# A change to a kernel

A Trainium2 kernel in raw Bass. Each change is traced through the code before it is run; then its result is given, and at the end why.

## The kernel

This version passes the check below. Parts that the changes do not touch are left out, as marked.

~~~python
import concourse.bass as bass
from concourse import mybir
from contextlib import ExitStack
def conv_attn_ssm_moe(nc, x, xT, dw1, pw1, b1, dw2, pw2, b2, gamma, w_zdt, w_xbc, conv_w, conv_b,
                      dt_bias, a_log, d_skip, gnorm_w, norm_w, w_outT, routerT, w1T, w3T, w2T, out):
    fp32, bf16, f32r = mybir.dt.float32, mybir.dt.bfloat16, mybir.dt.float32r
    ALU, ACT, AX = mybir.AluOpType, mybir.ActivationFunctionType, mybir.AxisListType
    P = 128
    TILES = x.shape[0] // P
    NT = 8
    SEQ = NT * P
    C = x.shape[1]
    H, HD, NS = 8, 32, 32
    DI = H * HD
    TAPS = 4
    LAG = 6
    ATANH = [1.0, 0.33333157962211934, 0.20012429465084794, 0.1398064909942622, 0.14087686162896493]
    E, TOP = 8, 2
    HID = w1T.shape[2]
    HC = [(P * k, min(P, HID - P * k)) for k in range(-(-HID // P))]
    TOKENS = TILES * P
    REGION = TOKENS + P
    SLOTS = TOP * TILES + E
    ROW = C + 2
    GROUP = 4
    DIGITS = GROUP + 2
    PAD = TOP * TOKENS
    LN_EPS, RMS_EPS, FLT_EPS = 1e-5, 1e-5, 1.1920928955078125e-07
    ctx = ExitStack()
    with ctx:
        def sb(name, shape, dt=fp32):
            return ctx.enter_context(nc.sbuf_tensor(name, shape, dt))
        def ps(name, shape, dt=fp32):
            return ctx.enter_context(nc.psum_tensor(name, shape, dt))
        def sem(name):
            return ctx.enter_context(nc.semaphore(name))
        ident = sb("ident", [P, P])
        identb = sb("identb", [P, P], bf16)
        tri = sb("tri", [P, P])
        ones = sb("ones", [P, P])
        HP = P // 2
# ... lines 42 to 53 left out
        XT, X = sb("XT", [P, SEQ]), sb("X", [P, NT, C])
        QH, QL = sb("QH", [P, 2, SEQ], f32r), sb("QL", [P, 2, SEQ], f32r)
        V = sb("V", [P, NT, C])
        PR, PT = sb("PR", [P, SEQ]), sb("PT", [P, SEQ])
        NM, RS, RG = sb("NM", [P, NT]), sb("RS", [P, NT]), sb("RG", [P, NT])
        TA = sb("TA", [P, NT, C])
        BN = sb("BN", [P, NT, 6])
        MV = sb("MV", [P, NT, 2])
        st = sb("st", [P, 7, 4])
        XN = sb("XN", [P, 2, C])
        TR = sb("TR", [P, NT, C])
        XNT = sb("XNT", [P, 2 * P])
        XBC = sb("XBC", [P, 3, TAPS - 1 + SEQ])
        CV, TH = sb("CV", [P, 3, 2 * P]), sb("TH", [P, 3, 2 * P])
        SX = sb("SX", [P, 2, 3, 2 * P])
        CTP = sb("CTP", [P, 2, 2 * P])
        TZ = sb("TZ", [P, 2, DI])
        SZ = sb("SZ", [P, 3, 2, DI])
        dts = sb("dts", [P, 10, 2, H])
        DT = sb("DT", [P, 2, 2, H])
        CT = sb("CT", [P, 2, 2, H])
        ECUM, ETOT, DEC = (sb(n, [P, 2, 2, H]) for n in ("ECUM", "ETOT", "DEC"))
        R1 = sb("R1", [P, 2, H])
        C3 = sb("C3", [P, 3, 2, H], bf16)
        R1b = sb("R1b", [P, 2, H])
        CT3, NCT3 = sb("CT3", [P, 2, P], bf16), sb("NCT3", [P, 2, 2, P], bf16)
        XDT = sb("XDT", [P, 2, DI + HD])
        XW, YO, Y2 = (sb(n, [P, DI]) for n in ("XW", "YO", "Y2"))
        YG = sb("YG", [P, DI])
        BNAT, GT = sb("BNAT", [P, P]), sb("GT", [P, P])
        ED, M = sb("ED", [P, H, P]), sb("M", [P, H, P])
        ST, STE = sb("ST", [P, DI]), sb("STE", [P, DI])
        SQ, SS = sb("SQ", [P, DI]), sb("SS", [P, 1])
        RY = sb("RY", [P, 2, 2])
        YT = sb("YT", [P, 2, P])
# ... lines 89 to 91 left out
        XA = sb("XA", [P, TOP, NT, ROW])
        VT = sb("VT", [P, NT * P])
        rT = sb("rT", [P, E])
        LG, PB, OHS, SA, PM = (sb(n, [P, NT, E]) for n in ("LG", "PB", "OHS", "SA", "PM"))
        OH = sb("OH", [P, TOP, NT, E])
        M8 = sb("M8", [P, NT, 8])
        IX = sb("IX", [P, NT, 8], mybir.dt.uint32)
        IXF = sb("IXF", [P, NT, TOP])
        r8 = sb("r8", [P, 6, NT])
        PCT = sb("PCT", [P, 2, NT, E])
        OFF = sb("OFF", [P, NT + 1, E])
        iota8, ebase = sb("iota8", [P, E]), sb("ebase", [P, E])
        TOK = sb("TOK", [P, NT])
        SLF = sb("SLF", [P, TOP, NT])
        SL = sb("SL", [P, TOP, NT], mybir.dt.uint32)
        ZT = XA[:].rearrange("p a t c -> p (a t) c")
        ZI = sb("ZI", [P, E], mybir.dt.uint32)
        pidx = sb("pidx", [P, 1])
        NTE, CTE = sb("NTE", [P, E]), sb("CTE", [P, E])
        NTI = sb("NTI", [P, E], mybir.dt.int32)
        itile = sb("itile", [P, SLOTS])
        GE = SX[:].rearrange("p a m t -> p (a m t)")[:, 0:SLOTS * E].rearrange("p (t e) -> p t e", e=E)
        TB = sb("TB", [P, 3, SLOTS])
        EXPERT = sb("EXPERT", [P, SLOTS + DIGITS])
        DIGS = sb("DIGS", [P, SLOTS + 1])
        TBI = sb("TBI", [P, 2, SLOTS + 1], mybir.dt.int32)
        W1, W3 = sb("W1", [P, E * HID]), sb("W3", [P, E * HID])
        W2 = sb("W2", [P, E, len(HC), C])
        GX = sb("GX", [P, GROUP, ROW])
        GXT = TA[:, 0:2, :]
        SH = XT[:, 0:2 * HID].rearrange("p (a h) -> p a h", a=2)
        HH = X[:].rearrange("p t c -> p (t c)")[:, 0:2 * HID].rearrange("p (a h) -> p a h", a=2)
        HT = V[:].rearrange("p t c -> p (t c)")[:, 0:2 * len(HC) * P].rearrange("p (a k t) -> p a k t", a=2, t=P)
        YE = sb("YE", [P, GROUP, C])
        DIX = sb("DIX", [P, GROUP, 1], mybir.dt.uint32)
        GATE = sb("GATE", [P, GROUP, 1])
        xg = nc.dram_tensor("rows_by_expert", [E * REGION + E * P, ROW], fp32, kind="Internal").ap()
        zt = nc.dram_tensor("padding_rows", [E * P, ROW], fp32, kind="Internal").ap()
        yg = nc.dram_tensor("results_by_choice", [PAD + 2 * E * P, C], fp32, kind="Internal").ap()
        pX, pY = ps("pX", [P, 2 * 512]), ps("pY", [P, 2 * 512])
        pa, pb, pc, pd = (ps(n, [P, 512]) for n in ("pa", "pb", "pc", "pd"))
        S = {}
# ... lines 134 to 137 left out
        def s(name):
            if name not in S:
                S[name] = sem(name)
            return S[name]
        def upto(eng, name, base, c):
            if not isinstance(base, int):
                eng.wait_ge(s(name), base + c)
            elif base + c > 0:
                eng.wait_ge(s(name), min(base + c, TILES))
        def apart(eng):
            eng.sem_inc(s("apart"), 1)
        class Steps:
            def __init__(self, eng, name, base, c, tiles, per_tile):
                self.eng, self.sem, self.n = eng, s(name), 0
                self.start, self.total = base * per_tile + c * per_tile, tiles * per_tile
            def then(self, ins, last=False):
                self.n += 1
                assert self.n < self.total
                if last:
                    ins.then_inc(self.sem, self.total - self.n + 1)
                    self.n = self.total
                else:
                    ins.then_inc(self.sem, 1)
                self.eng.wait_ge(self.sem, self.start + self.n)
        def there(base, c):
            return not isinstance(base, int) or 0 <= base + c < TILES
        block = ctx.enter_context(nc.Block())
        def batches(eng, step):
            for i in range(TILES + 2 * NT - 1):
                step(i // NT * NT, i % NT)
        NLOAD = 2 + 3 + 2 + 3 + 3 + 2 + 1 + 1
        @block.sync
        def _(sp):
            def load(dst, src):
                sp.dma_start(dst, src).then_inc(s("loaded"), 16)
# ... lines 173 to 196 left out
            def load_expert(dst, src):
                sp.dma_start(dst, src).then_inc(s("experts_loaded"), 16)
# ... lines 199 to 205 left out
            def load_xT(n):
                sp.wait_ge(s("v_ps"), n * NT)
                sp.dma_start(XT[:], xT[n * P:n * P + P, :]).then_inc(s("xT_loaded"), 16)
# ... lines 209 to 223 left out
            def fetch(t, j):
                row = sp.value_load(TBI[0:1, 0, bass.ds(t + j, 1)], min_val=0, max_val=E * REGION + (E - 1) * P)
                if not (isinstance(t, int) and t == 0):
                    sp.wait_ge(s("gxt_ps"), t + j + 1 - GROUP)
                    sp.wait_ge(s("dix_ready"), t + j + 1 - GROUP)
                sp.dma_start(GX[:, j, :], xg[bass.ds(row, P), :]).then_inc(s(f"gx{j}_loaded"), 16)
# ... lines 230 to 236 left out
            def y_load(b):
                for c_ in range(TOP):
                    src = yg[bass.ds(b * NT * P + c_ * TOKENS, NT * P), :].rearrange("(t p) c -> p t c", p=P)
                    sp.dma_start(Y01[b % len(Y01)][c_], src).then_inc(s(f"y{b % len(Y01)}_loaded"), 16)
# ... lines 241 to 245 left out
        def _(pe):
            mm = nc.tensor.matmul
            def project_q(halves):
                for h in halves:
                    mm(pX[:, 512 * h:512 * h + 512], pw1s[:], XT[:, 512 * h:512 * h + 512], start=True, stop=True).then_inc(s("q_ps"), NT // 2)
            def project_v():
                for j in range(NT):
                    last = mm(pX[:, P * j:P * j + P], XT[:, P * j:P * j + P], pw2s[:], start=True, stop=True)
                last.then_inc(s("v_ps"), NT)
            def rows_of_x(base, grp):
                upto(pe, "xa_ready", base, 4 * grp - 12)
                for j in range(4):
                    last = nc.tensor.transpose(pc[:, P * j:P * j + P], XA[:, 0, 4 * grp + j, 0:C], ident[:])
                last.then_inc(s("vT_ps"), 4)
            def logits(base):
                upto(pe, "vT_ready", base, -NT)
                for j in range(NT):
                    last = mm(pc[:, 256 + E * j:256 + E * j + E], VT[:, P * j:P * j + P], rT[:], start=True, stop=True, skip_group_check=True)
                last.then_inc(s("logits_ps"), NT)
            def step(base, i):
# ... lines 266 to 294 left out
                if front_b:
# ... lines 296 to 299 left out
                    upto(pe, "yo_ready", base, k)
                    mm(pd[:, 0:DI + H], XNT[:, P:2 * P], wz[:], start=True, stop=True).then_inc(s("z_ps"), 1)
                if there(base, e):
                    upto(pe, "m_ready", base, e + 1)
# ... lines 304 to 318 left out
                if there(base, k):
                    upto(pe, "bc_ready", base, k + 1)
                    upto(pe, "t_ready", base, o)
                    for m in range(3):
                        last = nc.tensor.transpose(pa[:, P * m:P * m + P], SX[:, par, m, tk], ident[:])
                    mm(pa[:, 3 * P:4 * P], SX[:, par, 2, tk], CTP[:, par, tk], start=True, stop=True, skip_group_check=True).then_inc(s("xs_ready"), 1)
                if decays:
                    upto(pe, "c3_ready", base, d + 2)
                    upto(pe, "st_ready", base, k)
                    upto(pe, "yo_ready", base, k)
                    nc.tensor.transpose(pd[:, :].bitcast(bf16)[0:48, 0:P], C3[:].rearrange("p a b c -> p (a b c)"), identb[:]).then_inc(s("ct3_ps"), 2)
                if there(base, k):
                    upto(pe, "ct3_ready", base, k + 1)
                    upto(pe, "pt_act", base, o + 1)
                    if front_b:
                        upto(pe, "xbc2_evac", base, fb + 2)
                    if base == 0 and k == 0:
# ... lines 336 to 349 left out
                        last = nc.tensor.transpose(pb[:, P * m:P * m + P], YG[:, P * m:P * m + P], ident[:])
                    last.then_inc(s("yT_ps"), 1)
                if base == 0 and i == 3:
                    pe.wait_ge(s("setup"), 1)
                if front_a:
                    upto(pe, "xn_ready", base, fa + 2)
                    upto(pe, "y2_ready", base, e + 1)
                    for j in range(2):
                        last = nc.tensor.transpose(pc[:, P * j:P * j + P], XN[:, j, :], ident[:])
                    last.then_inc(s("xnT_ps"), 2)
                if routes:
                    upto(pe, "y2_ready", base, e + 1)
                    rows_of_x(base, 0)
# ... lines 363 to 369 left out
                    last.then_inc(s("o_ps"), 1)
                if there(base, e):
                    upto(pe, "yT_ready", base, e + 1)
                    for m in range(2):
                        last = mm(pb[:, 0:C], YT[:, m, :], wo[:, m, :], start=m == 0, stop=m == 1)
                    last.then_inc(s("out_ps"), 1)
                if i == 0 and there(base, 0):
                    upto(pe, "exp_ready", base, 1)
                    project_v()
                if i in (2, 4) and there(base, NT):
                    if i == 2:
                        pe.wait_ge(s("xT_loaded"), 16 * (base // NT + 2))
                    upto(pe, "exp_ready", base, i + 1)
# ... lines 383 to 429 left out
            def x_T(t, j):
                j, t = j % GROUP, t + j // GROUP * GROUP
                pe.wait_ge(s(f"gx{j}_loaded"), t * 4 + 16)
                nc.tensor.transpose(pa[:, 0:P], GX[:, j, 0:C], ident[:]).then_inc(s("gxt_ps"), 1)
            def experts_of(t):
                packed = pe.value_load(TBI[0:1, 1, bass.ds(t, 1)], min_val=0, max_val=E ** DIGITS - 1)
                return [packed // E ** j % E for j in range(DIGITS)]
            def hidden(n, par, expert, between):
                pe.wait_ge(s("gxt_ready"), n)
                cols = bass.ds(expert * HID, HID)
                mm(pX[:, 512 * par:512 * par + HID], GXT[:, par, :], W1[:, cols], start=True, stop=True).then_inc(s("h1_ps"), 1)
                between()
                mm(pY[:, 512 * par:512 * par + HID], GXT[:, par, :], W3[:, cols], start=True, stop=True).then_inc(s("h3_ps"), 1)
            def hidden_T(n, par):
                pe.wait_ge(s("hh_ready"), n)
                if not (isinstance(n, int) and n == 1):
                    pe.wait_ge(s("hT_ready"), n - 1)
                for k, (h0, hn) in enumerate(HC):
                    last = nc.tensor.transpose(pc[0:hn, P * k:P * k + P], HH[:, par, h0:h0 + hn], ident[:])
                last.then_inc(s("hT_ps"), 1)
            def result(n, par, expert):
                pe.wait_ge(s("hT_ready"), n)
                if not isinstance(n, int) or n > 2:
                    pe.wait_ge(s("ye_ready"), n - 2)
                for k, (h0, hn) in enumerate(HC):
                    last = mm((pd, pb)[par][:, 0:C], HT[0:hn, par, k, :], W2[0:hn, bass.ds(expert, 1), k, :], start=k == 0, stop=k == len(HC) - 1)
                last.then_inc(s("y_ps"), 1)
            def group(t):
                experts = experts_of(t)
                for j in range(GROUP):
                    def between():
                        if not (isinstance(t, int) and t + j == SLOTS - 1):
                            x_T(t, j + 1)
                        if not (isinstance(t, int) and t + j == 0):
                            hidden_T(t + j, (j - 1) % 2)
                    hidden(t + j + 1, j % 2, experts[2 + j], between)
                    if not (isinstance(t, int) and t + j < 2):
                        result(t + j - 1, j % 2, experts[j])
# ... lines 468 to 477 left out
        def _(act):
            A = nc.scalar.activation
# ... lines 480 to 482 left out
            def take_q(base, halves):
                for h in halves:
                    q = slice(512 * h, 512 * h + 512)
                    act.wait_ge(s("q_ps"), base + NT // 2 + NT // 2 * h)
                    A(QH[:, base // NT % 2, q], pX[:, q], ACT.Identity, bias=pcol[:, 2:3]).then_inc(s("qh_ready"), NT // 2)
            def step(base, i):
                o, k, e, d = i - 1, i - LAG, i - LAG - 1, i - 5
                fa, fb = i - 3, i - 4
                front_a, front_b = i % 2 == 1 and there(base, fa), i % 2 == 0 and there(base, fb)
                decays, routes = i % 2 == 1 and there(base, d), i == 0 and there(base, -2 * NT)
                dpar, kpar = (d // 2) % 2, (k // 2) % 2
                if front_b:
                    upto(act, "t2_ready", base, fb - 6)
                    for j in range(2):
                        last = A(TR[:, fb % NT + j, :], TA[:, fb % NT + j, :], ACT.Identity, bias=st[:, 5, j:j + 1], scale=st[:, 6, j:j + 1])
                    last.then_inc(s("tr_ready"), 2)
                if there(base, o):
                    upto(act, "pT_ps", base, o + 1)
                    upto(act, "o_ps", base, o)
                    A(PT[:], pY[:], ACT.Copy).then_inc(s("pt_act"), 1)
                if i % 2 == 0 and there(base, k):
                    upto(act, "sx_ready", base, k + 2)
                    A(CTP[0:NS, kpar, :], SX[NS:2 * NS, kpar, 2, :], ACT.Copy).then_inc(s("bc_ready"), 2)
                if front_a:
                    upto(act, "norm_ready", base, fa + 2)
                    upto(act, "xnT_ps", base, fa)
                    for j in range(2):
                        last = A(XN[:, j, :], TA[:, fa % NT + j, :], ACT.Identity, bias=st[:, 5, 2 + j:3 + j], scale=st[:, 4, 2 + j:3 + j])
                    last.then_inc(s("xn_ready"), 2)
                if front_b:
                    for j in range(2):
                        upto(act, "z_ps", base, fb + j + 1)
                        upto(act, "sz_ready", base, fb)
                        A(TZ[:, j, :], (pb, pd)[j][:, 0:DI], ACT.Tanh).then_inc(s("tz_ready"), 1)
                if decays:
                    upto(act, "cum1", base, d + 2)
                    A(ECUM[:, dpar], CT[:, 0], ACT.Exp)
                    A(ETOT[:, dpar], CT[:, 1], ACT.Exp).then_inc(s("ecum_ready"), 2)
                    upto(act, "dec_in", base, d + 2)
                    A(DEC[:, dpar], R1b[:], ACT.Exp).then_inc(s("dec_exp"), 2)
                if i == 1 and there(base, -2 * NT):
                    upto(act, "lsub_ready", base, -NT)
                    A(PB[:], LG[:], ACT.Exp).then_inc(s("pexp_ready"), NT)
                if there(base, i):
                    upto(act, "nm_ready", base, i + 1)
                    upto(act, "pT_ps", base, i)
                    upto(act, "rg_ready", base, i - 1)
                    A(PR[:], pX[:], ACT.Exp, bias=NM[:, i:i + 1], accum_out=RS[:, i:i + 1]).then_inc(s("exp_ready"), 1)
                if front_b:
                    upto(act, "nau_ready", base, fb + 2)
                    A(dts[:, 2], dts[:, 1], ACT.Exp).then_inc(s("enau_ready"), 2)
                if routes:
                    normed(base, 1)
                if there(base, k):
                    upto(act, "xs_ready", base, k + 1)
                    upto(act, "state_ps", base, k)
                    A(BNAT[:], pa[:, 2 * P:3 * P], ACT.Copy).then_inc(s("bnat_ready"), 1)
                    upto(act, "m_ready", base, k)
                    A(GT[:], pa[:, 3 * P:4 * P], ACT.Copy).then_inc(s("gT_ready"), 1)
                if decays:
                    upto(act, "ct3_ps", base, d + 2)
                    A(CT3[0:48, dpar, :], pd[:, :].bitcast(bf16)[0:48, 0:P], ACT.Copy)
                    A(NCT3[0:48, dpar], pd[:, :].bitcast(bf16)[0:48, None, 0:P].broadcast_to([48, 2, P]), ACT.Copy, scale=-1.0).then_inc(s("ct3_ready"), 2)
                if there(base, e):
                    upto(act, "yg_ready", base, e + 1)
                    upto(act, "sst_ready", base, e)
                    A(SQ[:], YG[:], ACT.Square, accum_out=SS[:]).then_inc(s("ss_ready"), 1)
                    upto(act, "yT_ps", base, e + 1)
                    A(YT[:].rearrange("p a b -> p (a b)"), pb[:, 0:DI], ACT.Copy).then_inc(s("yT_ready"), 1)
                if front_a:
                    upto(act, "xnT_ps", base, fa + 2)
                    A(XNT[:], pc[:, 0:2 * P], ACT.Copy).then_inc(s("xnT_ready"), 2)
                if routes:
                    rows_of_x(base, 0)
                if there(base, k):
                    upto(act, "d_ps", base, k + 1)
                    A(ED[:].rearrange("p h t -> p (h t)"), pY[:], ACT.Exp).then_inc(s("expD_ready"), 1)
                if routes:
                    rows_of_x(base, 1)
                if front_b:
                    fo = (fb % NT) * P + TAPS - 1
                    upto(act, "xbc01_evac", base, fb + 2)
                    upto(act, "sx_ready", base, fb)
                    for m in range(3):
# ... lines 567 to 570 left out
                if front_a:
                    fo = (fa % NT) * P + TAPS - 1
                    upto(act, "xbc2_ps", base, fa + 2)
                    A(XBC[:, 2, fo:fo + 256], pY[:, 0:256], ACT.Copy).then_inc(s("xbc2_evac"), 2)
                    upto(act, "xbc01_ps", base, fa + 2)
                    A(XBC[:, 0:2, fo:fo + 256], pc[:].rearrange("p (m t) -> p m t", m=2), ACT.Copy).then_inc(s("xbc01_evac"), 2)
                if decays:
                    upto(act, "conv_ready", base, d + 2)
                    upto(act, "sx_ready", base, d)
                    A(TH[:], CV[:], ACT.Tanh).then_inc(s("th_ready"), 2)
                if i == 7 and there(base, -NT):
                    upto(act, "rstd2_ready", base, 0)
                    if base == NT:
                        act.wait_ge(s("zt_saved"), 32)
                    else:
                        act.wait_ge(s("scattered0"), base * 16 - 16 * NT)
                    normed(base + NT, 0)
                if i == 0 and there(base, 0):
                    upto(act, "v_ps", base, NT)
                    upto(act, "o_ps", base, 0)
                    A(V[:].rearrange("p j c -> p (j c)"), pX[:], ACT.Copy).then_inc(s("v_copied"), NT)
                if i == 2 and there(base, -2 * NT):
                    upto(act, "xa_ready", base, -NT)
                    if base > 2 * NT:
                        act.wait_ge(s("scattered1"), base * 16 - 32 * NT)
                    A(XA[:, 1, :, 0:C], XA[:, 0, :, 0:C], ACT.Copy).then_inc(s("xa_copied"), NT)
            def normed(base, grp):
                for j in range(4 * grp, 4 * grp + 4):
                    last = A(XA[:, 0, j, 0:C], T2[:, base - 2 * NT + j, :], ACT.Identity, bias=rs2[:, 2, j:j + 1], scale=rs2[:, 1, j:j + 1])
                last.then_inc(s("xa_ready"), 4)
            def rows_of_x(base, grp):
                upto(act, "vT_ps", base, 4 * grp - 12)
                A(VT[:, 512 * grp:512 * grp + 512], pc[:], ACT.Copy).then_inc(s("vT_ready"), 4)
            take_q(0, [0, 1])
            act.wait_ge(s("loaded"), 16 * NLOAD)
            A(hrow[:, 1, :], hrow[:, 1, :], ACT.Exp).then_inc(s("a_exp"), 1)
            act.wait_ge(s("masks"), 1)
            batches(act, step)
            def rows_T(n, par):
                act.wait_ge(s("gxt_ps"), n)
                A(GXT[:, par, :], pa[:, 0:P], ACT.Copy).then_inc(s("gxt_ready"), 1)
            def silu(n, par):
                act.wait_ge(s("h1_ps"), n)
                A(SH[:, par, :], pX[:, 512 * par:512 * par + HID], ACT.Silu).then_inc(s("silu_ready"), 1)
            def gate(t, j):
                n = t + j + 1
                act.wait_ge(s("y_ps"), n)
                act.wait_ge(s("dix_ready"), n)
                if not (isinstance(t, int) and t == 0):
                    act.wait_ge(s(f"ye{j}_scattered"), t * 4)
                A(YE[:, j, :], (pd, pb)[j % 2][:, 0:C], ACT.Copy, scale=GATE[:, j, 0:1]).then_inc(s("ye_ready"), 1)
            def group(t):
                for j in range(GROUP):
                    if not (isinstance(t, int) and t + j == SLOTS - 1):
                        rows_T(t + j + 2, (j + 1) % 2)
                    silu(t + j + 1, j % 2)
                    if j >= 2:
                        gate(t, j - 2)
                    elif not (isinstance(t, int) and t == 0):
                        gate(t - GROUP, GROUP + j - 2)
# ... lines 631 to 644 left out
        def _(pool):
# ... lines 646 to 691 left out
            SPREAD = {(4, 1): (2,), (4, 2): (3, 4), (5, 0): (5,), (5, 1): (6,), (5, 3): (7,),
                      (6, 0): (8,), (6, 1): (9,), (6, 2): (10,), (6, 3): (11,),
                      (7, 0): (12,), (7, 1): (13,), (7, 2): (14,), (7, 3): (15,)}
            def norm_for_experts(base):
                upto(pool, "mv2_ready", base, 0)
                steps = Steps(pool, "norm2_steps", base, -NT, NT, 1)
                apart(pool)
                steps.then(g.tensor_scalar(rs2[:, 0, :], MV2[:, :, 1], LN_EPS, 1.0, ALU.add, ALU.mult))
                steps.then(g.tensor_tensor(rs2[:, 1, :], rs2[:, 0, :], mhalf[:, 0:1].broadcast_to([P, NT]), ALU.pow))
                steps.then(g.tensor_tensor(rs2[:, 0, :], MV2[:, :, 0], rs2[:, 1, :], ALU.mult), True)
                apart(pool)
                g.tensor_scalar(rs2[:, 2, :], rs2[:, 0, :], -1.0, 1.0, ALU.mult, ALU.mult).then_inc(s("rstd2_ready"), NT)
# ... lines 704 to 708 left out
                def scatters(place):
                    if there(base, -2 * NT) and not last_scatter:
                        for j in SPREAD.get((i, place), ()):
                            scatter_rows(j)
# ... lines 713 to 770 left out
            def bias_x(base, h):
                pool.wait_ge(s(f"x{h}_loaded"), 2 * base + 16)
                g.tensor_tensor(X[:, 4 * h:4 * h + 4, :], X[:, 4 * h:4 * h + 4, :], b2b[:, None, :].broadcast_to([P, 4, C]), ALU.add).then_inc(s("x_biased"), 4)
            def scatter_rows(j):
                g.indirect_dma_start(xg, bass.IndirectOffsetOnAxis(ap=SL[:, j // NT, j % NT:j % NT + 1], axis=0), XA[:, j // NT, j % NT, :], None).then_inc(s(f"scattered{j // NT}"), 16)
# ... lines 776 to 780 left out
            def put(t, j):
                pool.wait_ge(s("ye_ready"), t + j + 1)
                apart(pool)
                g.indirect_dma_start(yg, bass.IndirectOffsetOnAxis(ap=DIX[:, j, :], axis=0), YE[:, j, :], None).then_inc(s(f"ye{j}_scattered"), 16)
# ... lines 785 to 788 left out
        def _(dve):
            v = nc.vector
            tt, ts, stt = v.tensor_tensor, v.tensor_scalar, v.scalar_tensor_tensor
            def take_ql(base, halves):
                for h in halves:
                    q = slice(512 * h, 512 * h + 512)
                    dve.wait_ge(s("qh_ready"), base + NT // 2 + NT // 2 * h)
                    stt(QL[:, base // NT % 2, q], pX[:, q], pcol[:, 2:3], QH[:, base // NT % 2, q].bitcast(fp32), ALU.add, ALU.subtract).then_inc(s("q_ready"), NT // 2)
            def route_a(base):
                bc = lambda a: a[:, :, None].broadcast_to([P, NT, E])
                steps = Steps(dve, "route_a_steps", base, -2 * NT, NT, 4)
                then = steps.then
                if base > 2 * NT:
                    dve.wait_ge(s("scattered1"), base * 16 - 32 * NT)
                v.tensor_copy(XA[:, 0, :, C + 1], TOK[:])
                ts(XA[:, 1, :, C + 1], TOK[:], float(TOKENS), None, ALU.add)
                upto(dve, "pexp_ready", base, -NT)
                then(v.tensor_reduce(r8[:, 1, :], PB[:], AX.X, ALU.add))
                then(v.reciprocal(r8[:, 2, :], r8[:, 1, :]))
                then(ts(TOK[:], TOK[:], float(NT * P), None, ALU.add))
                then(tt(PB[:], PB[:], bc(r8[:, 2, :]), ALU.mult))
                yield
                apart(dve)
                for j in range(NT):
                    last = v.max(M8[:, j, :], PB[:, j, :])
                then(last)
                yield
                apart(dve)
                for j in range(NT):
                    last = v.max_index(IX[:, j, :], M8[:, j, :], PB[:, j, :])
                then(last)
                then(v.tensor_copy(IXF[:], IX[:, :, 0:TOP]))
                for c_ in range(TOP):
                    last = tt(OH[:, c_], iota8[:, None, :].broadcast_to([P, NT, E]), bc(IXF[:, :, c_]), ALU.is_equal)
                then(last)
                tt(OHS[:], OH[:, 0], OH[:, 1], ALU.add).then_inc(s("onehot_ready"), NT)
                yield
                then(tt(r8[:, 3, :], M8[:, :, 0], M8[:, :, 1], ALU.add))
                then(ts(r8[:, 4, :], r8[:, 3, :], 1e-9, None, ALU.add))
                then(v.reciprocal(r8[:, 5, :], r8[:, 4, :]), True)
                for c_ in range(TOP):
                    last = tt(XA[:, c_, :, C], M8[:, :, c_], r8[:, 5, :], ALU.mult)
                last.then_inc(s("xb_ready"), NT)
# ... lines 832 to 845 left out
            def step(base, i):
# ... lines 847 to 854 left out
                CUM, TOT = CT[:, 0], CT[:, 1]
                def conv(tap, m):
                    fo = (d % NT) * P
                    return stt(CV[:, m, :], XBC[:, m, fo + tap:fo + tap + 256], cw[:, m, tap:tap + 1], CV[:, m, :], ALU.mult, ALU.add)
                def route_on():
                    next(routing[base], None)
                if i % 2 == 0 and there(base, k):
                    upto(dve, "th_ready", base, k + 2)
                    stt(SX[:, par].rearrange("p a b -> p (a b)"), TH[:].rearrange("p a b -> p (a b)"), 1.0, CV[:].rearrange("p a b -> p (a b)"), ALU.add, ALU.mult).then_inc(s("sx_ready"), 2)
                if decays:
                    upto(dve, "cum_ps", base, d + 2)
                    upto(dve, "dec_exp", base, d)
                    tt(CT[:].rearrange("p m a h -> p (m a) h"), pc[:, 0:4 * H].rearrange("p (n h) -> p n h", h=H),
                       hrow[:, 1:2, :].broadcast_to([P, 4, H]), ALU.mult).then_inc(s("cum1"), 2)
                    upto(dve, "cv_evac", base, d + 2)
                    for m in range(3):
                        last = conv(2, m)
                    last.then_inc(s("conv_tap2"), 2)
                if there(base, i):
                    upto(dve, "s_ready", base, i + 1)
                    upto(dve, "exp_ready", base, i - NT + 1)
                    v.tensor_reduce(NM[:, i:i + 1], pX[:], AX.X, ALU.max, negate=True).then_inc(s("nm_ready"), 1)
                if decays:
                    upto(dve, "cum1", base, d + 2)
                    upto(dve, "ct3_ps", base, d)
                    v.tensor_copy(C3[:, 0], CUM).then_inc(s("cum2"), 2)
                    tt(R1b[:], TOT, CUM, ALU.subtract).then_inc(s("dec_in"), 2)
                    upto(dve, "cum2", base, d + 2)
                    tt(R1[:], CUM, C3[:, 0], ALU.subtract).then_inc(s("cum3"), 2)
                    upto(dve, "cum3", base, d + 2)
                    v.tensor_copy(C3[:, 1], R1[:]).then_inc(s("cum4"), 2)
                    upto(dve, "cum4", base, d + 2)
                    tt(C3[:, 2], R1[:], C3[:, 1], ALU.subtract).then_inc(s("c3_ready"), 2)
                if i == 1 and routes:
                    routing[base] = route_a(base)
                    route_on()
                if front_b:
                    for j in range(2):
                        bank = (pb, pd)[j]
                        upto(dve, "tz_ready", base, fb + j + 1)
                        stt(SZ[:, fslot, j, :], TZ[:, j, :], 1.0, bank[:, 0:DI], ALU.add, ALU.mult).then_inc(s("sz_ready"), 1)
                        tt(dts[:, 0, j, :], bank[:, DI:DI + H], hrow[:, 0, :], ALU.add).then_inc(s("u_ready"), 1)
                    upto(dve, "u_ready", base, fb + 2)
                    stt(dts[:, 1], dts[:, 0], -1.0, dts[:, 0], ALU.mult, ALU.min).then_inc(s("nau_ready"), 2)
                    ts(dts[:, 3], dts[:, 0], 0.0, None, ALU.max)
                    steps = Steps(dve, "softplus_steps", base, fb, 2, 8)
# ... lines 901 to 933 left out
                    ts(RG[:, o % NT:o % NT + 1], RG[:, o % NT:o % NT + 1], pcol[:, 4:5], None, ALU.mult).then_inc(s("rg_ready"), 1)
                if front_b:
                    steps.then(stt(DT[:, fpar], dts[:, 7], 2.0, dts[:, 3], ALU.mult, ALU.add), True)
                    v.nop().then_inc(s("dt_ready"), 2)
                if i in (1, 2) and routes:
                    route_on()
                if decays:
                    upto(dve, "conv_tap2", base, d + 2)
                    for m in range(3):
                        last = conv(1, m)
                    last.then_inc(s("conv_tap1"), 2)
                if there(base, k):
                    upto(dve, "expD_ready", base, k + 1)
                    upto(dve, "gT_ready", base, k + 1)
                    upto(dve, "ydiag_ps", base, k)
                    tt(M[:], ED[:], GT[:, None, :].broadcast_to([P, H, P]), ALU.mult).then_inc(s("m_ready"), 1)
                if there(base, o):
                    upto(dve, "rg_ready", base, o + 1)
                    upto(dve, "o_ps", base, o + 1)
                    if o % 4 == 0:
                        upto(dve, "x_biased", base, o + 4)
                    stt(TA[:, o % NT, :], pa[:, 0:C], RG[:, o % NT:o % NT + 1], X[:, o % NT, :], ALU.mult, ALU.add).then_inc(s("t_ready"), 1)
                if there(base, e):
                    upto(dve, "out_ps", base, e + 1)
                    upto(dve, "ry_ready", base, e + 1)
                    upto(dve, "tr_ready", base, e + 1)
                    t2 = T2[:, base + e, :]
                    stt(t2, pb[:, 0:C], RY[:, 1, 0:1], TR[:, e % NT, :], ALU.mult, ALU.add).then_inc(s("t2_ready"), 1)
                if there(base, o):
                    upto(dve, "t_ready", base, o + 1)
                    v.bn_stats(BN[:, o % NT, :], TA[:, o % NT, :]).then_inc(s("bn_ready"), 1)
                if there(base, e):
                    upto(dve, "t2_ready", base, e + 1)
                    apart(dve)
                    v.bn_stats(BN2[:, e % NT, :], t2).then_inc(s("bn2_ready"), 1)
                if decays:
                    upto(dve, "conv_tap1", base, d + 2)
                    for m in range(3):
                        last = conv(0, m)
                    last.then_inc(s("conv_ready"), 2)
                if there(base, o):
                    upto(dve, "bn_ready", base, o + 1)
# ... lines 976 to 979 left out
                if there(base, k) and k % NT != 0:
                    upto(dve, "state_ps", base, k + 1)
                    upto(dve, "y2_ready", base, k)
                    tt(v3(YO), v3(pd), b3(ECUM), ALU.mult).then_inc(s("yo_ready"), 1)
                if there(base, e):
                    if e % NT == 0:
# ... lines 986 to 989 left out
                if there(base, k):
                    if k % NT != 0:
                        upto(dve, "ste_ready", base, k + 1)
                        tt(ST[0:NS, :], STE[0:NS, :], pd[0:NS, DI:2 * DI], ALU.add).then_inc(s("st_ready"), 1)
                    else:
                        upto(dve, "state_ps", base, k + 1)
                        v.tensor_copy(ST[0:NS, :], pd[0:NS, DI:2 * DI]).then_inc(s("st_ready"), 1)
                        v.nop().then_inc(s("yo_ready"), 1)
                if i in (1, 2) and routes:
                    route_on()
# ... lines 1000 to 1006 left out
                if i == 0 and routes:
# ... lines 1008 to 1013 left out
                    upto(dve, "lmax_ready", base, -NT)
                    tt(LG[:], LG[:], r8[:, 0, :, None].broadcast_to([P, NT, E]), ALU.subtract).then_inc(s("lsub_ready"), NT)
            dve.wait_ge(s("q_loaded"), 16 * 5)
            ts(pw1s[:], pw1s[:], pcol[:, 0:1], None, ALU.mult)
# ... lines 1018 to 1067 left out
            def gated(n, par):
                dve.wait_ge(s("silu_ready"), n)
                dve.wait_ge(s("h3_ps"), n)
                tt(HH[:, par, :], SH[:, par, :], pY[:, 512 * par:512 * par + HID], ALU.mult).then_inc(s("hh_ready"), 1)
            def turned(n, par):
                dve.wait_ge(s("hT_ps"), n)
                v.tensor_copy(HT[:, par].rearrange("p k t -> p (k t)"), pc[:, 0:P * len(HC)]).then_inc(s("hT_ready"), 1)
            def take_gates(t, j):
                dve.wait_ge(s(f"gx{j}_loaded"), t * 4 + 16)
                if not (isinstance(t, int) and t == 0):
                    dve.wait_ge(s(f"ye{j}_scattered"), t * 4)
                v.tensor_copy(DIX[:, j, :], GX[:, j, C + 1:C + 2])
                v.tensor_copy(GATE[:, j, :], GX[:, j, C:C + 1]).then_inc(s("dix_ready"), 1)
            def group(t):
                for j in range(GROUP):
                    if not (isinstance(t, int) and t + j == 0):
                        turned(t + j, (j - 1) % 2)
                    gated(t + j + 1, j % 2)
                    take_gates(t, j)
# ... lines 1087 to 1097 left out
def kernel(**inputs):
# ... lines 1099 to 1126 left out
    for name, v in laid_out.items():
        v = _np.ascontiguousarray(v)
        arrays[f"in_{name}_dram"] = v
        args.append(nc.dram_tensor(f"in_{name}_dram", v.shape, _mybir.dt.from_np(v.dtype), kind="ExternalInput").ap())
    out = nc.dram_tensor("out_dram", (batch * height * width, chans), _mybir.dt.from_np(x.dtype), kind="ExternalOutput").ap()
# ... lines 1132 to 1135 left out
~~~

## The check

Each version is built for the chip and then run in the instruction-level simulator with its race detector on. The run must end, and the outputs must be finite and agree with the reference within bounds. A version can fail by a data race, a semaphore race, a deadlock, NaN or inf, wrong values, a read of memory that it has not written, or a refusal by the build. The simulator fills memory that was never written with NaN and refuses most reads of bytes that still belong to an earlier tile.

## Change 1, to the kernel above

~~~diff
--- before.py
+++ after.py
@@ -322,11 +322,6 @@
                     for m in range(3):
                         last = nc.tensor.transpose(pa[:, P * m:P * m + P], SX[:, par, m, tk], ident[:])
                     mm(pa[:, 3 * P:4 * P], SX[:, par, 2, tk], CTP[:, par, tk], start=True, stop=True, skip_group_check=True).then_inc(s("xs_ready"), 1)
-                if decays:
-                    upto(pe, "c3_ready", base, d + 2)
-                    upto(pe, "st_ready", base, k)
-                    upto(pe, "yo_ready", base, k)
-                    nc.tensor.transpose(pd[:, :].bitcast(bf16)[0:48, 0:P], C3[:].rearrange("p a b c -> p (a b c)"), identb[:]).then_inc(s("ct3_ps"), 2)
                 if there(base, k):
                     upto(pe, "ct3_ready", base, k + 1)
                     upto(pe, "pt_act", base, o + 1)
@@ -373,6 +368,11 @@
                     for m in range(2):
                         last = mm(pb[:, 0:C], YT[:, m, :], wo[:, m, :], start=m == 0, stop=m == 1)
                     last.then_inc(s("out_ps"), 1)
+                if decays:
+                    upto(pe, "c3_ready", base, d + 2)
+                    upto(pe, "st_ready", base, k)
+                    upto(pe, "yo_ready", base, k)
+                    nc.tensor.transpose(pd[:, :].bitcast(bf16)[0:48, 0:P], C3[:].rearrange("p a b c -> p (a b c)"), identb[:]).then_inc(s("ct3_ps"), 2)
                 if i == 0 and there(base, 0):
                     upto(pe, "exp_ready", base, 1)
                     project_v()
@@ -491,18 +491,14 @@
                 front_a, front_b = i % 2 == 1 and there(base, fa), i % 2 == 0 and there(base, fb)
                 decays, routes = i % 2 == 1 and there(base, d), i == 0 and there(base, -2 * NT)
                 dpar, kpar = (d // 2) % 2, (k // 2) % 2
-                if front_b:
-                    upto(act, "t2_ready", base, fb - 6)
-                    for j in range(2):
-                        last = A(TR[:, fb % NT + j, :], TA[:, fb % NT + j, :], ACT.Identity, bias=st[:, 5, j:j + 1], scale=st[:, 6, j:j + 1])
-                    last.then_inc(s("tr_ready"), 2)
                 if there(base, o):
                     upto(act, "pT_ps", base, o + 1)
                     upto(act, "o_ps", base, o)
                     A(PT[:], pY[:], ACT.Copy).then_inc(s("pt_act"), 1)
                 if i % 2 == 0 and there(base, k):
-                    upto(act, "sx_ready", base, k + 2)
-                    A(CTP[0:NS, kpar, :], SX[NS:2 * NS, kpar, 2, :], ACT.Copy).then_inc(s("bc_ready"), 2)
+                    upto(act, "conv_ready", base, k + 2)
+                    upto(act, "sx_ready", base, k)
+                    A(TH[:], CV[:], ACT.Tanh).then_inc(s("th_ready"), 2)
                 if front_a:
                     upto(act, "norm_ready", base, fa + 2)
                     upto(act, "xnT_ps", base, fa)
@@ -528,9 +524,16 @@
                     upto(act, "pT_ps", base, i)
                     upto(act, "rg_ready", base, i - 1)
                     A(PR[:], pX[:], ACT.Exp, bias=NM[:, i:i + 1], accum_out=RS[:, i:i + 1]).then_inc(s("exp_ready"), 1)
+                if i % 2 == 0 and there(base, k):
+                    upto(act, "sx_ready", base, k + 2)
+                    A(CTP[0:NS, kpar, :], SX[NS:2 * NS, kpar, 2, :], ACT.Copy).then_inc(s("bc_ready"), 2)
                 if front_b:
                     upto(act, "nau_ready", base, fb + 2)
                     A(dts[:, 2], dts[:, 1], ACT.Exp).then_inc(s("enau_ready"), 2)
+                    upto(act, "t2_ready", base, fb - 6)
+                    for j in range(2):
+                        last = A(TR[:, fb % NT + j, :], TA[:, fb % NT + j, :], ACT.Identity, bias=st[:, 5, j:j + 1], scale=st[:, 6, j:j + 1])
+                    last.then_inc(s("tr_ready"), 2)
                 if routes:
                     normed(base, 1)
                 if there(base, k):
@@ -539,10 +542,6 @@
                     A(BNAT[:], pa[:, 2 * P:3 * P], ACT.Copy).then_inc(s("bnat_ready"), 1)
                     upto(act, "m_ready", base, k)
                     A(GT[:], pa[:, 3 * P:4 * P], ACT.Copy).then_inc(s("gT_ready"), 1)
-                if decays:
-                    upto(act, "ct3_ps", base, d + 2)
-                    A(CT3[0:48, dpar, :], pd[:, :].bitcast(bf16)[0:48, 0:P], ACT.Copy)
-                    A(NCT3[0:48, dpar], pd[:, :].bitcast(bf16)[0:48, None, 0:P].broadcast_to([48, 2, P]), ACT.Copy, scale=-1.0).then_inc(s("ct3_ready"), 2)
                 if there(base, e):
                     upto(act, "yg_ready", base, e + 1)
                     upto(act, "sst_ready", base, e)
@@ -557,6 +556,10 @@
                 if there(base, k):
                     upto(act, "d_ps", base, k + 1)
                     A(ED[:].rearrange("p h t -> p (h t)"), pY[:], ACT.Exp).then_inc(s("expD_ready"), 1)
+                if decays:
+                    upto(act, "ct3_ps", base, d + 2)
+                    A(CT3[0:48, dpar, :], pd[:, :].bitcast(bf16)[0:48, 0:P], ACT.Copy)
+                    A(NCT3[0:48, dpar], pd[:, :].bitcast(bf16)[0:48, None, 0:P].broadcast_to([48, 2, P]), ACT.Copy, scale=-1.0).then_inc(s("ct3_ready"), 2)
                 if routes:
                     rows_of_x(base, 1)
                 if front_b:
@@ -574,10 +577,6 @@
                     A(XBC[:, 2, fo:fo + 256], pY[:, 0:256], ACT.Copy).then_inc(s("xbc2_evac"), 2)
                     upto(act, "xbc01_ps", base, fa + 2)
                     A(XBC[:, 0:2, fo:fo + 256], pc[:].rearrange("p (m t) -> p m t", m=2), ACT.Copy).then_inc(s("xbc01_evac"), 2)
-                if decays:
-                    upto(act, "conv_ready", base, d + 2)
-                    upto(act, "sx_ready", base, d)
-                    A(TH[:], CV[:], ACT.Tanh).then_inc(s("th_ready"), 2)
                 if i == 7 and there(base, -NT):
                     upto(act, "rstd2_ready", base, 0)
                     if base == NT:
@@ -858,9 +857,6 @@
                     return stt(CV[:, m, :], XBC[:, m, fo + tap:fo + tap + 256], cw[:, m, tap:tap + 1], CV[:, m, :], ALU.mult, ALU.add)
                 def route_on():
                     next(routing[base], None)
-                if i % 2 == 0 and there(base, k):
-                    upto(dve, "th_ready", base, k + 2)
-                    stt(SX[:, par].rearrange("p a b -> p (a b)"), TH[:].rearrange("p a b -> p (a b)"), 1.0, CV[:].rearrange("p a b -> p (a b)"), ALU.add, ALU.mult).then_inc(s("sx_ready"), 2)
                 if decays:
                     upto(dve, "cum_ps", base, d + 2)
                     upto(dve, "dec_exp", base, d)
@@ -874,17 +870,9 @@
                     upto(dve, "s_ready", base, i + 1)
                     upto(dve, "exp_ready", base, i - NT + 1)
                     v.tensor_reduce(NM[:, i:i + 1], pX[:], AX.X, ALU.max, negate=True).then_inc(s("nm_ready"), 1)
-                if decays:
-                    upto(dve, "cum1", base, d + 2)
-                    upto(dve, "ct3_ps", base, d)
-                    v.tensor_copy(C3[:, 0], CUM).then_inc(s("cum2"), 2)
-                    tt(R1b[:], TOT, CUM, ALU.subtract).then_inc(s("dec_in"), 2)
-                    upto(dve, "cum2", base, d + 2)
-                    tt(R1[:], CUM, C3[:, 0], ALU.subtract).then_inc(s("cum3"), 2)
-                    upto(dve, "cum3", base, d + 2)
-                    v.tensor_copy(C3[:, 1], R1[:]).then_inc(s("cum4"), 2)
-                    upto(dve, "cum4", base, d + 2)
-                    tt(C3[:, 2], R1[:], C3[:, 1], ALU.subtract).then_inc(s("c3_ready"), 2)
+                if i % 2 == 0 and there(base, k):
+                    upto(dve, "th_ready", base, k + 2)
+                    stt(SX[:, par].rearrange("p a b -> p (a b)"), TH[:].rearrange("p a b -> p (a b)"), 1.0, CV[:].rearrange("p a b -> p (a b)"), ALU.add, ALU.mult).then_inc(s("sx_ready"), 2)
                 if i == 1 and routes:
                     routing[base] = route_a(base)
                     route_on()
@@ -937,6 +925,17 @@
                     v.nop().then_inc(s("dt_ready"), 2)
                 if i in (1, 2) and routes:
                     route_on()
+                if decays:
+                    upto(dve, "cum1", base, d + 2)
+                    upto(dve, "ct3_ps", base, d)
+                    v.tensor_copy(C3[:, 0], CUM).then_inc(s("cum2"), 2)
+                    tt(R1b[:], TOT, CUM, ALU.subtract).then_inc(s("dec_in"), 2)
+                    upto(dve, "cum2", base, d + 2)
+                    tt(R1[:], CUM, C3[:, 0], ALU.subtract).then_inc(s("cum3"), 2)
+                    upto(dve, "cum3", base, d + 2)
+                    v.tensor_copy(C3[:, 1], R1[:]).then_inc(s("cum4"), 2)
+                    upto(dve, "cum4", base, d + 2)
+                    tt(C3[:, 2], R1[:], C3[:, 1], ALU.subtract).then_inc(s("c3_ready"), 2)
                 if decays:
                     upto(dve, "conv_tap2", base, d + 2)
                     for m in range(3):
~~~

### Trace

1. Hunks in order.
- PE: the `decays` transpose of C3 into `pd` (`ct3_ps`) moves from before the `k` block to after `out_ps`.
- ACT: TR (`tr_ready`) moves from the step's start to after `enau_ready`. TH (`th_ready`) moves from the end of the odd step to the next even step, with waits on `conv_ready` k+2 and `sx_ready` k. CTP (`bc_ready`) moves after PR. CT3/NCT3 (`ct3_ready`) moves after ED.
- DVE: SX (`sx_ready`) moves after NM. The C3 chain (`cum2`, `dec_in`, `cum3`, `cum4`, `c3_ready`) moves from before `if i == 1 and routes:` to after the second `route_on()`.
No buffer, shape or total increment changes.

2. PE: does the `k` block now wait for a count the later transpose gives? It waits for `ct3_ready` at base+k+1. At i=7, k=1 and d=2, so the need is 2. Step 5 (d=0) supplied 2. At i=8, k=2 and the need is 3; step 7 supplied 4. The transpose one odd step earlier covers each need.

3. PE bank `pd`: can the later transpose overwrite a result DVE has not read? It waits for `st_ready` and `yo_ready` only to base+k, which covers tile k-1. DVE reads `pd` for tile k in YO and ST after `state_ps` k+1. Whether PE issues that state matmul before or after the new place lies in left-out lines of PE `step`. This stays open as a possible race.

4. TH: at i=6, k=0; ACT waits for `conv_ready` 2. DVE gave d=0 its `conv_ready` in step 5, without needing TH. DVE at i=6 issues NM before waiting for `th_ready` 2, and ACT issues TH before PR. After PR, ACT waits for `sx_ready` 2 for CTP, which DVE issues right after NM. At i=8 the numbers are each two higher. `upto(act, "sx_ready", base, k)` protects the previous reader of TH. No cycle here.

5. TR: at i=4, fb=0, its two tiles are 0 and 1. The wait before it, `nau_ready` 2, is met by DVE after `tz_ready`, which ACT issued earlier in the same step. DVE's consumer needs `tr_ready` e+1, first 1 at i=7. This closes for the consumer. The rewriting of `st` is in left-out Pool lines.

6. CT3 after ED: ED waits for `d_ps` k+1, whose PE block needs only the earlier `ct3_ready` of step 2. With dpar = (d//2)%2 the slots alternate, so the later copy fills the other slot from the one in use at k = d-1. The even-step use of the new slot comes afterwards and waits for `ct3_ready`. This closes.

7. DVE's `dec_in` against ACT, ordinary odd step. ACT waits `upto(act, "dec_in", base, d + 2)` before PR of tile i. DVE now gives `dec_in` after the RG work of o=i-1, whose exponential was issued by ACT in step i-1. The printed lines before it show no need for PR of tile i; the rest of 901–933 is left out. No cycle is shown here.

8. Does the answer change at i=1 of a batch that routes? Take base=16, i=1: d=-4, so base+d=12. With `there(16, -4)` and `there(16, -16)` both true, `decays` holds and PB is due.
- ACT order: `cum1` 14, then the wait on `dec_in` at 16-4+2=14, then DEC, and only then `A(PB[:], LG[:], ACT.Exp).then_inc(s("pexp_ready"), NT)`.
- DVE order: CT (`cum1`), conv tap 2, NM, then `routing[base] = route_a(base)` and `route_on()`. The first segment of `route_a` runs `upto(dve, "pexp_ready", base, -NT)`, a need of 8. Only this PB instruction supplies it, being the first with base ≥ 16. `dec_in` to 14 follows later in DVE's stream.
ACT waits for DVE's `dec_in`, and DVE waits for ACT's `pexp_ready`. Waits in each stream are met in program order, so neither advances.

9. Could an earlier `dec_in` satisfy ACT? The pairs give 2 each: step 13 (d=8) gives 10, step 15 (d=10) gives 12. The need of 14 comes only from the block stuck behind `route_on()`. In the old order the block stood before the route, which broke the cycle.

10. Is base=16 with `decays` reached? It needs TILES ≥ 13. The value of x.shape[0] is left out, but `base > 2 * NT` and the `else` beside `base == NT` serve several batches of 8, so 16 or more tiles are indicated. DVE's `routes` definition is left out; its guard pairs with ACT's `there(base, -2 * NT)`.

11. Weighing: the two-engine cycle at base=16, i=1 occurs on every schedule. The `pd` overlap in step 3 would be met earlier but rests on unseen placement. The forecast is a hang with ACT at `dec_in` and DVE at `pexp_ready`.

Verdict before the run: it deadlocks (chance of passing: 4 in 100).

### Result

The version failed with a data race.

~~~text
PsumBankConflict: PSUM bank conflict (core 0): PE WRITE(pc) and the earlier DVE READ(pc) both use PSUM bank 6, partitions 0-31, and nothing orders them: the earlier instruction is DVE instruction #59 and engine PE is only synchronized with DVE instructions through #58.
Prior Instruction I-12202 : DVE TensorTensor out=[dt.float32@CT_set:[[32, 128], [1, 32]]] in=[dt.float32@pc_set:[[512, 128], [1, 32]], dt.float32@hrow_set+8:[[24, 128], [0, 4], [1, 8]]] op=AluOpType.mult  update:S[cum1]+=2
Current Instruction I-592 :  PE Matmult wait:S[xn_ready]>=4 out=[dt.float32@pc_set:[[512, 128], [1, 128]]] in=[dt.float32@ident_set:[[128, 128], [1, 128]], dt.float32@XN_set:[[256, 128], [1, 128]]] start_tensor_calc=True stop_tensor_calc=True is_transpose=True tile_size=(128, 128) tile_position=(0, 0) 
~~~

## Trying a fix

The message names a DVE read of `pc` with `update:S[cum1]+=2`, the `tt(CT[:]...)` line, and a PE transpose of XN into `pc` that waits `xn_ready>=4`. Count 4 is fa=2, so i=5 and d=0. PE used to wait for `c3_ready` 2 before `front_a`; on DVE that follows `cum1`. Moving the C3 transpose past `out_ps` took this cover away. PE needs `cum1` d+2 at the old place, ahead of every later writer of `pc`. The move of the CT3 copies behind YT, XNT and ED likewise removed the cover that `yT_ready`, `xnT_ready` and `expD_ready` gave to `pd`; unless a left-out line already waits for it, PE needs `ct3_ready` d+2 after the transpose. Trace step 8 holds too when TILES is at least 13: PB must precede ACT's `dec_in` wait.

~~~diff
--- before.py
+++ after.py
@@ -323,4 +323,6 @@
                         last = nc.tensor.transpose(pa[:, P * m:P * m + P], SX[:, par, m, tk], ident[:])
                     mm(pa[:, 3 * P:4 * P], SX[:, par, 2, tk], CTP[:, par, tk], start=True, stop=True, skip_group_check=True).then_inc(s("xs_ready"), 1)
+                if decays:
+                    upto(pe, "cum1", base, d + 2)
                 if there(base, k):
                     upto(pe, "ct3_ready", base, k + 1)
@@ -374,4 +376,5 @@
                     upto(pe, "yo_ready", base, k)
                     nc.tensor.transpose(pd[:, :].bitcast(bf16)[0:48, 0:P], C3[:].rearrange("p a b c -> p (a b c)"), identb[:]).then_inc(s("ct3_ps"), 2)
+                    upto(pe, "ct3_ready", base, d + 2)
                 if i == 0 and there(base, 0):
                     upto(pe, "exp_ready", base, 1)
@@ -511,4 +514,7 @@
                         upto(act, "sz_ready", base, fb)
                         A(TZ[:, j, :], (pb, pd)[j][:, 0:DI], ACT.Tanh).then_inc(s("tz_ready"), 1)
+                if i == 1 and there(base, -2 * NT):
+                    upto(act, "lsub_ready", base, -NT)
+                    A(PB[:], LG[:], ACT.Exp).then_inc(s("pexp_ready"), NT)
                 if decays:
                     upto(act, "cum1", base, d + 2)
@@ -517,7 +523,4 @@
                     upto(act, "dec_in", base, d + 2)
                     A(DEC[:, dpar], R1b[:], ACT.Exp).then_inc(s("dec_exp"), 2)
-                if i == 1 and there(base, -2 * NT):
-                    upto(act, "lsub_ready", base, -NT)
-                    A(PB[:], LG[:], ACT.Exp).then_inc(s("pexp_ready"), NT)
                 if there(base, i):
                     upto(act, "nm_ready", base, i + 1)
~~~

PE now passes DVE's read of `pc` before it transposes XN. DVE gives `cum1` early in the step, so that wait should close no cycle. PB needs only `lsub_ready`, given a step earlier. The new `ct3_ready` wait needs `d_ps` to be issued earlier, which is likely but rests on left-out lines. The main risk is the state result in `pd`: if PE writes it before the moved transpose, DVE's read races. That leaves the outcome uncertain. Chance of passing: 50 in 100.

The patched version deadlocked.

~~~text
DeadlockException: Deadlock detected!
simulate(): machine quiescent with 8 timeline(s) still parked — deadlock:
  Core 0: ACT waits for DVE, DVE waits for ACT.
  The program has branches, so an instruction said to be still to come may never run.
  Core 0: ACT is stuck at I-7333 (EventSemaphore, just before kernel.py:524): dec_in (Sem204) is 2 and must be >= 4. DVE I-12375 (TensorTensor, kernel.py:935) would add 2, but comes 5 instructions after I-12368, where DVE is stuck; 30 more instructions would add to it.
  Core 0: DVE is stuck at I-12368 (TensorTensor, kernel.py:908): gT_ready (Sem159) is 1 and must be >= 2. ACT I-7343 (Activation, kernel.py:547) would add 1, but comes 6 instructions after I-7333, where ACT is stuck; 62 more instructions would add to it.
[cut]
~~~

### A second try, on top of the first

The first fault is gone: the run passed step 5 and a deadlock that it hid now shows; the printed message is cut. ACT holds `dec_in` at 2 and needs 4, which is d+2 with d=2, so i=7 and k=1. DVE holds `gT_ready` at 1 and needs 2, k+1, at a wait in left-out lines ahead of the moved C3 chain. ACT gives `gT_ready` only after DEC, and DEC needs `dec_in`; DVE gives `dec_in` only after that wait. Trace step 7 met this pair but saw no cycle. The change caused it by carrying the `R1b` line along with the C3 chain. `R1b` needs only `cum1`, and its earlier reader is covered by the `dec_exp` wait, so it can return ahead of the route block while the C3 chain stays late.

~~~diff
--- before.py
+++ after.py
@@ -877,4 +877,7 @@
                     upto(dve, "th_ready", base, k + 2)
                     stt(SX[:, par].rearrange("p a b -> p (a b)"), TH[:].rearrange("p a b -> p (a b)"), 1.0, CV[:].rearrange("p a b -> p (a b)"), ALU.add, ALU.mult).then_inc(s("sx_ready"), 2)
+                if decays:
+                    upto(dve, "cum1", base, d + 2)
+                    tt(R1b[:], TOT, CUM, ALU.subtract).then_inc(s("dec_in"), 2)
                 if i == 1 and routes:
                     routing[base] = route_a(base)
@@ -933,5 +936,4 @@
                     upto(dve, "ct3_ps", base, d)
                     v.tensor_copy(C3[:, 0], CUM).then_inc(s("cum2"), 2)
-                    tt(R1b[:], TOT, CUM, ALU.subtract).then_inc(s("dec_in"), 2)
                     upto(dve, "cum2", base, d + 2)
                     tt(R1[:], CUM, C3[:, 0], ALU.subtract).then_inc(s("cum3"), 2)
~~~

DVE now gives `dec_in` before it can wait for `gT_ready`, so ACT runs DEC, PR, BNAT and GT, and DVE proceeds to the C3 chain. Each pair of tiles still adds 2 to `dec_in`, once. The route cycle is also closed on both engines. Step 7 is the first in which tile k's state result in `pd` meets the moved transpose; its place on PE is left out, so a race there may still appear and keeps the odds moderate. Chance of passing: 50 in 100.

The patched version passed the check.

On every schedule that the check explored, the pass bears out the `cum1` wait and the early `dec_in`; the patched version was not run on a chip. It may order more than needed: if no left-out PE line between the two places writes `pc`, the `cum1` wait could stand just before `front_a`'s transposes. The `ct3_ready` wait, resting on left-out lines and untested alone, gives up PE's overlap with ACT's copies, and `R1b` loses its move. Either early `dec_in` or early PB opens the route cycle. "Trace step 7 met this pair" is false: it weighed `dec_in` against PR.

## Why change 1 failed

The message and the PSUM page of the Trainium skill give the rule: two engines on one bank and quadrant must be ordered. Before the change, `upto(pe, "c3_ready", base, d + 2)` protected `pc` because DVE gives that count after its CT read. On a chip the collision can raise `PSUM_COLLISION` and give wrong data. The second fault's rule: a producer may not stand behind a wait whose own supplier waits for it; `R1b`'s old place ahead of DVE's middle section ensured this.

The trace in hindsight. The gap is in steps 2 and 3. Both follow the moved transpose, but only as the supplier of `ct3_ready` and as a writer of `pd`. Neither asks what its `c3_ready` wait had guarded besides C3. Listing PE's accesses between the old and new places shows the `front_a` transposes into `pc`.

Step 7 tested the moved `dec_in` only against PR and left lines 901–933 open. ACT's list of what stands behind the `dec_in` wait also holds BNAT and GT, and DVE needed `gT_ready` there. The second run stopped on that at i=7.

The cycle of steps 8 and 9 agrees with the printed order, but no run shows it: the first run stopped at i=5 and the second at i=7 of the first batch. The patched version opens it on both engines. Step 11 treated this later hang as the first failure. The `pd` race that step 3 left open did not appear when the patched version passed, with the transpose's `st_ready` and `yo_ready` waits unchanged.

To carry over. When a wait moves later in any engine's stream, check every access it is moved past for another engine's access that the wait had been ordering indirectly, in PSUM bank by bank, starting at the first trip where both blocks run. When a producer moves later, check each wait it is moved past against everything that stands behind its consumer's wait.
